# A change to a kernel

A Trainium2 kernel in raw Bass. Each change is traced through the code before it is run; then its result is given, and at the end why.

## The inputs

From the reference program:

~~~python
kernel_name = 'mk_gnn_resnorm_d2_gnn_r8_9e4f00'
~~~

The reference program's inputs, by name, type and shape:

~~~text
x: float32 [1250, 768]
src: int32 [20000]
dst: int32 [20000]
edge_weight1: float32 [20000, 1]
L0_gnn_W_ah: float32 [768, 768]
L0_gnn_b_ah: float32 [768]
L0_gnn_W0: float32 [768, 768]
L0_gnn_a_src0: float32 [4, 192]
L0_gnn_a_dst0: float32 [4, 192]
L0_gnn_b0: float32 [768]
L0_gnn_W1: float32 [768, 768]
L0_gnn_a_src1: float32 [4, 192]
L0_gnn_a_dst1: float32 [4, 192]
L0_gnn_b1: float32 [768]
L0_gnn_W2: float32 [768, 768]
L0_gnn_a_src2: float32 [4, 192]
L0_gnn_a_dst2: float32 [4, 192]
L0_gnn_b2: float32 [768]
L0_gnn_W_out: float32 [2304, 768]
L0_gnn_b_out: float32 [768]
L1_gnn_W1: float32 [768, 2048]
L1_gnn_a1_src: float32 [4, 512]
L1_gnn_a1_dst: float32 [4, 512]
L1_gnn_b1: float32 [2048]
L1_gnn_W2: float32 [2048, 768]
L1_gnn_a2_src: float32 [1, 768]
L1_gnn_a2_dst: float32 [1, 768]
L1_gnn_b2: float32 [768]
~~~

## The kernel

This version passes the check below. Parts that the changes do not touch are left out, as marked.

~~~python
import concourse.bass as bass
from concourse import mybir
from contextlib import ExitStack
F32 = mybir.dt.float32
F32R = mybir.dt.float32r
BF16 = mybir.dt.bfloat16
U16 = mybir.dt.uint16
I16 = mybir.dt.int16
I32 = mybir.dt.int32
ALU = mybir.AluOpType
ACT = mybir.ActivationFunctionType
AX = mybir.AxisListType
N = 1250
D = 768
E = 20000
T = 125
NT = N // T
KD = D // 128
RUN = 4
ER = E // (RUN * T)
# ... lines 21 to 26 stand in the diff
HC0 = C0 + 2
H1, C1 = 4, 512
HALF1 = C1 // 2
DH = N // 2
# ... lines 31 to 45 left out
        sb = lambda name, shape, dt: ctx.enter_context(nc.sbuf_tensor(f"{name}_{n}", shape, dt))
        pb = lambda name, shape: ctx.enter_context(nc.psum_tensor(f"{name}_{n}", shape, F32))
        sems = []
        def sem(name):
            sems.append(nc.alloc_semaphore(f"{name}_{n}"))
            return sems[-1]
# ... lines 52 to 68 left out
        self.eng, self.sem, self.n = eng, sem, 0
# ... lines 70 to 73 left out
def counts_and_x1(nc, core, src, dst, x, w_ah, b_ah, w_gat, a_gat):
    ident, CT, G, x1T = core.ident, core.CT, core.G, core.x1T
    BT = 2 * T
    NB = NT // 2
    CH = [(0, 418), (418, 416), (834, 416)]
    with ExitStack() as ctx:
        sb, pb, sem = core.tools(ctx)
        dst_ends = sb("dst_ends", [ER, 2], F32)
        edge_col = sb("edge_col", [T, 2, RUN, 2 * ER], F32)
        tile_lo = sb("tile_lo", [NT, 2], F32)
        tile_lo_i = sb("tile_lo_i", [NT, 1], I32)
        run_no_i = sb("run_no_i", [NT, ER], I32)
        meets = sb("meets", [NT, 3, ER], F32)
# ... lines 87 to 89 left out
        node_no = sb("node_no", [T, N], I16)
        src_hot = sb("src_hot", [T, RUN, N], BF16)
        dst_hot = sb("dst_hot", [T, RUN, T], BF16)
        BY_DVE = RUN // 2
# ... lines 94 to 99 stand in the diff
        count_row = sb("count_row", [T, N], F32)
        edge_f = count_row[0:ER, 0:2 * RUN * T].rearrange("p (a e) -> p a e", a=2)
        w_raw = core.G_room[:, NT - 3:NT, :].rearrange("p t n -> p (t n)")[:, 0:4 * D].bitcast(F32).rearrange("p (a d) -> p a d", a=2)
        w_hi = sb("w_hi", [128, KD, D], F32R)
        w_lo = sb("w_lo", [128, KD, D], F32R)
        bias = sb("bias_ah", [128, KD], F32)
        x_in = core.first_room[0:T, 0:2 * D].rearrange("p (a d) -> p a d", a=2)
        xT_hi = sb("xT_hi", [128, KD, BT], F32R)
        xT_lo = sb("xT_lo", [128, KD, BT], F32R)
        x1_f = sb("x1_f", [128, 2, 2 * BT], F32)
        edge_i = x1_f[0:ER].rearrange("p a n -> p (a n)")[:, 0:2 * RUN * T].bitcast(I32).rearrange("p (a e) -> p a e", a=2)
# ... lines 111 to 117 stand in the diff
        steps = sem("steps")
        edges_turned = sem("edges_turned")
        cols_ready = sem("cols_ready")
        ranges_ready = sem("ranges_ready")
# ... lines 122 to 126 left out
        one_set = sem("one_set")
# ... lines 128 to 130 left out
        row_staged = sem("row_staged")
        mask_done = sem("mask_done")
# ... lines 133 to 141 left out
        x1_hi_done = sem("x1_hi_done")
        x1_lo_done = sem("x1_lo_done")
        weighed = ScoreWeights(nc, sb, sem, "wa0_by", 1, PAIR, 3, CONVS * H0 // 2 * KD, KD, 2, room=core.first_room[:, 2 * D:])
# ... lines 145 to 152 stand in the diff
                if k >= 2:
                    sp.wait_ge(w_split, 2 * (k - 1))
                sp.dma_start(w_raw[:, k % 2, :], w_ah[k * 128:(k + 1) * 128, :]).then_inc(w_in[k % 2], 16)
            for b in range(1, NB):
# ... lines 157 to 159 left out
        def _(pool):
            pool.iota(node_no[:], [[1, N]], base=0, channel_multiplier=0).then_inc(consts, 1)
            pool.iota(tile_lo_i[:], [[0, 1]], base=0, channel_multiplier=T).then_inc(consts, 1)
            pool.iota(run_no_i[:], [[1, ER]], base=0, channel_multiplier=0).then_inc(consts, 1)
# ... lines 164 to 167 left out
            for m in (band, ident_b, zeros_b):
                pool.memset(m[:], 0.0).then_inc(consts, 1)
            pool.wait_ge(consts, 6)
            pool.affine_select(out=ident_b[:], in_=ident_b[:], compare_op=ALU.not_equal, fill=1.0, base=0,
                               pattern=[[-1, T]], channel_multiplier=1).then_inc(consts, 1)
# ... lines 173 to 178 stand in the diff
                pool.wait_ge(w_split, 2 * k + 1)
                pool.tensor_tensor(w_lo[:, k, :], w_raw[:, k % 2, :], w_hi[:, k, :].bitcast(F32),
                                   ALU.subtract).then_inc(w_split, 1)
            weighed.loads(pool, lambda n: w_gat[n // KD, n % KD * 128:(n % KD + 1) * 128, :].rearrange("p (u c) -> p u c", u=1),
                          lambda g: a_gat[g:g + 1].rearrange("o a c -> o (a c)").broadcast_to([128, 2 * PAIR]))
        @block.vector
# ... lines 185 to 200 stand in the diff
            step(v.scalar_tensor_tensor(meets[:, 1, :], run_no_i[:], float(-ER), meets[:, 0, :], ALU.add, ALU.mult))
            step(v.scalar_tensor_tensor(meets[:, 2, :], run_no_i[:], 1.0, meets[:, 0, :], ALU.add, ALU.mult))
            step(v.tensor_reduce(out=range_f[:, 2:3], in_=meets[:, 1, :], axis=AX.X, op=ALU.min))
# ... lines 204 to 217 stand in the diff
                        at = bass.ds(first + j, 1)
                        hot = v.tensor_scalar(src_hot[:, h, :], node_no[:], edge_col[:, 0, h, at], None, ALU.is_equal)
                        if h < BY_DVE:
# ... lines 221 to 230 stand in the diff
            def rest_of_x(b, g):
                dve.wait_ge(xhi_done, b * 3 + (g + 1))
                v.tensor_tensor(xT_lo[:, 2 * g:2 * g + 2, :],
                                p_x[:, g % 2, 0:2 * BT].rearrange("p (k n) -> p k n", k=2),
                                xT_hi[:, 2 * g:2 * g + 2, :].bitcast(F32), ALU.subtract).then_inc(xlo_done, 1)
            def rest_of_x1(b, g):
                dve.wait_ge(x1_hi_done, b * 3 + (g + 1))
                at = bass.ds(b * BT, BT)
# ... lines 239 to 265 stand in the diff
                first = act.value_load(range_i[0:1, 0, bass.ds(t, 1)], min_val=0, max_val=ER - 1)
                count = act.value_load(range_i[0:1, 1, bass.ds(t, 1)], min_val=1, max_val=ER)
                before = act.value_load(range_i[0:1, 2, bass.ds(t, 1)], min_val=0, max_val=ER * NT)
                with act.Fori(0, count) as j:
                    at = bass.ds(first + j, 1)
                    for h in range(BY_ACT):
                        act.wait_ge(dst_ready, (before + j) * BY_ACT + (h + 1))
                        nc.scalar.activation(apart[:, h, :], node_no[:, bass.ds(t * T, T)], ACT.Square,
                                             bias=edge_col[:, 1, BY_DVE + h, at], scale=-1.0).then_inc(dst_apart, 1)
                    for h in range(BY_ACT):
                        act.wait_ge(dst_apart, (before + j) * BY_ACT + (h + 1))
                        act.wait_ge(hot_free, (before + j) * RUN + (BY_DVE + h + 1))
                        nc.scalar.activation(dst_hot[:, BY_DVE + h, :], apart[:, h, :], ACT.Relu, bias=one_col[:], scale=-1.0).then_inc(dst_ready, 1)
            def stage_row(t):
                act.wait_ge(counted, t + 1)
                act.wait_ge(mask_done, t + 1)
                act.wait_ge(row_turned, t * 3 + 1)
# ... lines 283 to 288 stand in the diff
                    act.wait_ge(row_turned, t * 3 + (i + 2))
                    nc.scalar.activation(CT[:, 4 * i:4 * i + k, bass.ds(t * T, T)],
                                         p_turn[0:T, i, 0:k * T].rearrange("p (k q) -> p k q", q=T),
                                         ACT.Copy).then_inc(ct_done, 1)
            def round_x(b, g):
                act.wait_ge(x_turned, b * 3 + (g + 1))
                nc.scalar.activation(xT_hi[:, 2 * g:2 * g + 2, :],
                                     p_x[:, g % 2, 0:2 * BT].rearrange("p (k n) -> p k n", k=2),
                                     ACT.Copy).then_inc(xhi_done, 1)
            def keep_x1(b, g):
# ... lines 299 to 305 left out
                for m in range(2):
                    last = nc.scalar.activation(x1_f[:, g % 2, m * BT:(m + 1) * BT], p_x[:, (g + 1) % 2, m * BT:(m + 1) * BT],
                                                ACT.Relu, bias=bias[:, 2 * g + m:2 * g + m + 1])
                last.then_inc(x1_relu, 1)
                act.wait_ge(x1_relu, b * 3 + (g + 1))
                nc.scalar.activation(x1T[0][:, 2 * g:2 * g + 2, bass.ds(b * BT, BT)],
                                     x1_f[:, g % 2, :].rearrange("p (k n) -> p k n", k=2),
                                     ACT.Copy).then_inc(x1_hi_done, 1)
            round_x(0, 0)
            round_x(0, 1)
            for b in range(NB):
# ... lines 317 to 322 stand in the diff
                stage_row(b * 2 + 1)
                keep_x1(b, 1)
                keep_x1(b, 2)
# ... lines 326 to 331 stand in the diff
        def _(pe):
# ... lines 333 to 344 stand in the diff
            for a in range(2):
                nc.tensor.matmul(p_turn[0:1, 2, a * NT:(a + 1) * NT], range_f[:, a:a + 1], ident[0:NT, 0:NT], start=True, stop=True)
            nc.tensor.matmul(p_turn[0:1, 2, 2 * NT:3 * NT], range_f[:, 1:2], later[:], start=True, stop=True).then_inc(ranges_turned, 1)
            nc.tensor.sem_inc(hot_free, RUN)
            nc.tensor.sem_inc(row_turned, 1)
            nc.tensor.sem_inc(ct_done, 1)
            def count(t):
                count_ = pe.value_load(range_i[0:1, 1, bass.ds(t, 1)], min_val=1, max_val=ER)
                before = pe.value_load(range_i[0:1, 2, bass.ds(t, 1)], min_val=0, max_val=ER * NT)
                for i, (a, w) in enumerate(CH):
                    nc.tensor.matmul(p_count[:, i, 0:w], ident_b[:], band[:, bass.ds(t * -T + (N - T + a), w)],
                                     start=True, stop=False, skip_group_check=True)
                with pe.Fori(0, count_) as j:
                    for h in range(RUN):
                        pe.wait_ge(hot_ready, (before + j) * RUN + (h + 1))
                        if h >= BY_DVE:
                            pe.wait_ge(dst_ready, (before + j) * BY_ACT + (h - BY_DVE + 1 + BY_ACT))
                        for i, (a, w) in enumerate(CH):
                            last = nc.tensor.matmul(p_count[:, i, 0:w], dst_hot[:, h, :], src_hot[:, h, a:a + w],
                                                    start=False, stop=False, skip_group_check=True)
                        last.then_inc(hot_free, 1)
                nc.tensor.matmul(p_count[:, 0, 0:2], zeros_b[:], src_hot[:, 0, 0:2], start=False, stop=True,
                                 skip_group_check=True).then_inc(counted, 1)
            def turn_row(t):
                pe.wait_ge(row_staged, t + 1)
                pe.wait_ge(ct_done, t * 3 + 1)
                for i in range(3):
                    for k in range(4 if i < 2 else 2):
                        q = 4 * i + k
                        last = nc.tensor.transpose(p_turn[0:T, i, k * T:k * T + T], count_row[:, q * T:q * T + T],
                                                   ident[0:T, 0:T])
                    last.then_inc(row_turned, 1)
            def turn_x(b, g):
# ... lines 378 to 386 left out
                for k in (2 * g, 2 * g + 1):
                    for i in range(2):
                        last = nc.tensor.transpose(p_x[:, g % 2, (k % 2) * BT + i * T:(k % 2) * BT + (i + 1) * T],
                                                   x_in[:, i, k * 128:(k + 1) * 128], ident[0:T, 0:T])
# ... lines 391 to 441 left out
class ScoreWeights:
    def __init__(self, nc, sb, sem, name, units, width, ring, chunks, per_vector, heads, slots=2, room=None):
# ... lines 444 to 472 left out
    def reduce(self, dve, n, out):
# ... lines 474 to 477 left out
        for j in range(self.heads):
            for kind in range(2):
# ... lines 480 to 483 left out
                self.nc.vector.tensor_tensor_reduce(out=self.junk[:, i % 2], in0=self.w[:, n % self.ring, :, cols],
                                                    in1=self.a[:, g % self.slots, :, kind, cols], scale=1.0, scalar=0.0,
                                                    op0=ALU.mult, op1=ALU.add, accum_out=out(kind, j)).then_inc(self.summed, 1)
def project(nc, core, xT, w, wa, h_rows, score_rows, width, col_src, u_col, v_col):
# ... lines 488 to 492 left out
    R = 2 * heads
    HG = 4
    GROUPS = heads // HG
    CH = [(0, 418), (418, 416), (834, 416)]
    ident, G = core.ident, core.G
    with ExitStack() as ctx:
        sb, pb, sem = core.tools(ctx)
# ... lines 500 to 510 left out
        most = sb("most", [T, HG, NT], F32)
# ... lines 512 to 527 left out
        maxed = sem("maxed")
# ... lines 529 to 544 left out
        def _(sp):
            def load_w(i):
                for u in range(2):
                    q = i * 2 + u
                    wait_apart(sp, split_done, q + 1)
                    sp.dma_start(w_raw[:, u, :, :], w[bass.ds(q, 1)].rearrange("o (k p) c -> p (o k) c", p=128)).then_inc(w_in[u], 16)
# ... lines 551 to 558 left out
            def store(i, heads_to_load):
                for u in range(2):
                    if i == iters - 1 and u:
                        load_first_head()
                    for part_no in range(2):
# ... lines 564 to 568 left out
                        if j < heads_to_load:
                            wait_apart(sp, maxed, i * (HG * NT) + ((j + 1) * NT + 2))
# ... lines 571 to 592 left out
        def _(pool):
# ... lines 594 to 598 left out
            for i in range(iters):
                for u in range(2):
                    pool.wait_ge(hi_done, i * 2 + (u + 1))
                    pool.tensor_tensor(w_lo[:, u, :, :], w_raw[:, u, :, :],
                                       w_hi[:, u, :, :].bitcast(F32), ALU.subtract).then_inc(split_done, 1)
        @block.vector
        def _(dve):
            v = nc.vector
            v.sem_inc(maxed, 2)
# ... lines 608 to 610 left out
            v.tensor_tensor(wa_lo[:], wa_flat, wa_hi[:].bitcast(F32), ALU.subtract).then_inc(wa_split, 1)
# ... lines 612 to 615 left out
            v.tensor_scalar(col_src[1][:, 0:heads, :], score[:, 0], SLOPE, None, ALU.mult)
            def maxima(q):
                for h in range(HG):
                    wait_apart(dve, row_in[h % 2], q * 64 + 32 * (h // 2 + 1))
# ... lines 620 to 626 stand in the diff
                dve.wait_ge(max_steps, q * 4 + 1)
                dve.wait_ge(maxed, q * (HG * NT) + (HG * NT + 2))
                v.tensor_tensor(tmp[:], most[:], dst_now[:], ALU.add).then_inc(max_steps, 1)
                dve.wait_ge(max_steps, q * 4 + 2)
                v.scalar_tensor_tensor(tmp2[:], tmp[:], SLOPE, tmp[:], ALU.mult, ALU.max).then_inc(max_steps, 1)
                dve.wait_ge(max_steps, q * 4 + 3)
                v.tensor_tensor(u_col[:, hs, :], dst_now[:], tmp2[:], ALU.subtract)
                v.scalar_tensor_tensor(v_col[:, hs, :], dst_now[:], SLOPE, tmp2[:], ALU.mult, ALU.subtract).then_inc(max_steps, 1)
# ... lines 635 to 639 left out
        def _(act):
# ... lines 641 to 644 left out
            for q in range(2):
                act.wait_ge(w_in[q], 16)
                a.activation(w_hi[:, q, :, :], w_raw[:, q, :, :], ACT.Copy).then_inc(hi_done, 1)
            act.wait_ge(rows_summed, 1)
            for b, (at, n) in enumerate(CH):
                last = a.activation(rows[:, at:at + n], p_r[:, b, 0:n], ACT.Copy)
# ... lines 651 to 658 left out
            def round_w(q):
                if q < 2 * iters:
                    act.wait_ge(w_in[q % 2], q // 2 * 16 + 16)
                    act.wait_ge(h_summed, (q + 1) * NT)
                    a.activation(w_hi[:, q % 2, :, :], w_raw[:, q % 2, :, :], ACT.Copy).then_inc(hi_done, 1)
            for i in range(iters):
                for u in range(2):
                    for t in range(NT):
                        if t == 2 and i + u:
                            round_w(2 * i + u + 1)
                        if (i, u, t) == (iters - 1, 0, 4):
                            act.wait_ge(first_turned, 1)
                            a.activation(turned_first[:], p_s[0:HG * NT, 0:2 * T].rearrange("p (a q) -> p a q", a=2), ACT.Copy).then_inc(first_kept, 1)
# ... lines 672 to 677 left out
                        a.activation(h_out[:, t // NH, t % NH, :, 0:cw],
                                     p_h[:, (u * NT + t) % 4, 0:width].rearrange("p (g c) -> p g c", g=per),
                                     ACT.Copy).then_inc(h_kept, 1)
            for kind in range(2):
                act.wait_ge(uv_turned, kind + 1)
                a.activation(turned_uv[:, kind, :], p_s[0:heads * NT, 0:T], ACT.Copy).then_inc(uv_kept, 1)
        @block.tensor
        def _(pe):
# ... lines 686 to 716 left out
            for kind, col in enumerate((u_col, v_col)):
                if kind:
                    pe.wait_ge(uv_kept, kind)
                nc.tensor.transpose(p_s[0:heads * NT, 0:T], col[:, 0:heads, :].rearrange("p h t -> p (h t)"),
                                    ident[0:T, 0:T]).then_inc(uv_turned, 1)
def aggregate_layer0(nc, core, h_rows, col_src, bias, turned_rows, w2, a2, w_out):
    ident, CT = core.ident, core.CT
# ... lines 724 to 728 left out
    RING = 4
    with ExitStack() as ctx:
        sb, pb, sem = core.tools(ctx)
# ... lines 732 to 770 left out
        def _(sp):
            sp.dma_start(b_col[:], bias).then_inc(bias_in, 16)
# ... lines 773 to 803 left out
        def _(act):
# ... lines 805 to 820 left out
            def keep(i, c):
                act.wait_ge(turned, i * CW + (c + 1 + CW))
                wait_apart(act, stored[c], i * 16 + 16)
                for b, k in ((0, 4), (1, 4), (2, 2)):
                    last = a.activation(out_f[:, c, 4 * b * T:(4 * b + k) * T], p_t[:, b, 0:k * T], ACT.Relu,
                                        bias=b_col[:, bass.ds(i, 1), c])
                last.then_inc(out_ready, 1)
            def body(i, first):
                for g in range(STEPS):
# ... lines 830 to 836 left out
                    for kind in range(2):
                        last = a.activation(e[:, g % RING, kind, :], uv[hh][:, kind, :], ACT.Exp,
                                            bias=col_src[kind][:, bass.ds(i * 2 + hh, 1), s])
# ... lines 840 to 921 left out
def project_layer1(nc, core, xT, x2_rows, w, wa, h_rows, score_rows, col_src, u_col, v_col):
    ident, G = core.ident, core.G
    UNITS = w.shape[0]
    heads = wa.shape[3]
    R = 2 * heads
# ... lines 927 to 933 left out
    with ExitStack() as ctx:
        sb, pb, sem = core.tools(ctx)
# ... lines 936 to 946 left out
        most = sb("most", [T, heads, NT], F32)
# ... lines 948 to 967 left out
        maxed = sem("maxed")
# ... lines 969 to 985 left out
        def _(sp):
# ... lines 987 to 990 left out
            def load_row(h):
                if h >= 2:
                    sp.wait_ge(maxed, (h - 1) * NT)
# ... lines 994 to 1023 left out
        def _(pool):
            for q in range(1, UNITS):
# ... lines 1026 to 1028 left out
                pool.tensor_tensor(w_lo[:, q % 2, :, 0:HALF1], unit(q), w_hi[:, q % 2, :, 0:HALF1].bitcast(F32), ALU.subtract).then_inc(w_split, 1)
        @block.scalar
        def _(act):
            a = nc.scalar
            def round_w(q):
# ... lines 1034 to 1036 left out
                a.activation(w_hi[:, q % 2, :, 0:HALF1], unit(q), ACT.Copy).then_inc(w_rounded, 1)
            def round_x(i):
                t = SEQ[i]
                for j, (k, ks) in enumerate(TURNS):
                    m = 2 * i + j
                    act.wait_ge(x_turned, m + 1)
                    a.activation(xT[0][:, k:k + ks, t * T:(t + 1) * T],
                                 p_r[:, m % 3, 0:ks * T].rearrange("p (k q) -> p k q", q=T), ACT.Copy).then_inc(x_rounded, 1)
            def spread_rows():
                act.wait_ge(rows_turned, 1)
                a.activation(rows[:], p_s[0:heads * NT, 0:T], ACT.Copy).then_inc(rows_kept, 1)
# ... lines 1048 to 1056 left out
            for n in range(TILES):
# ... lines 1058 to 1068 left out
                a.activation(h_out[:, t // NH, t % NH, 0, :], p_h[:, n % 4, 0:HALF1], ACT.Copy).then_inc(h_rounded, 1)
                if n == UV_AT + 5:
                    act.wait_ge(uv_turned, 1)
                    a.activation(turned_uv[:], p_s[0:heads * NT, 0:2 * T].rearrange("p (a q) -> p a q", a=2), ACT.Copy).then_inc(uv_kept, 1)
# ... lines 1073 to 1076 left out
        def _(dve):
# ... lines 1078 to 1081 left out
            v.tensor_tensor(wa_lo, wa_flat, wa_hi.bitcast(F32), ALU.subtract).then_inc(wa_split, 1)
            def rest_of_x(i):
                t = SEQ[i]
                for j, (k, ks) in enumerate(TURNS):
                    m = 2 * i + j
                    at = slice(t * T, (t + 1) * T)
                    dve.wait_ge(x_rounded, m + 1)
                    v.tensor_tensor(xT[1][:, k:k + ks, at], p_r[:, m % 3, 0:ks * T].rearrange("p (k q) -> p k q", q=T),
                                    xT[0][:, k:k + ks, at].bitcast(F32), ALU.subtract).then_inc(x_split, 1)
            def spread_scores():
                dve.wait_ge(score_kept, NT)
                v.tensor_copy(col_src[0][:, 0:heads, :], score[:, 0])
                v.tensor_scalar(col_src[1][:, 0:heads, :], score[:, 0], SLOPE, None, ALU.mult)
            def maximum(m):
                h, t = divmod(m, NT)
                if m == 0:
                    dve.wait_ge(mask_in, 32)
                if t == 0:
                    dve.wait_ge(row_in[h % 2], 32 * (h // 2 + 1))
# ... lines 1101 to 1107 stand in the diff
                dve.wait_ge(max_steps, 1)
                v.scalar_tensor_tensor(tmp2[:], tmp[:], SLOPE, tmp[:], ALU.mult, ALU.max).then_inc(max_steps, 1)
                dve.wait_ge(max_steps, 2)
                v.tensor_tensor(u_col[:, 0:heads, :], score[:, 1], tmp2[:], ALU.subtract)
                v.scalar_tensor_tensor(v_col[:, 0:heads, :], score[:, 1], SLOPE, tmp2[:], ALU.mult, ALU.subtract).then_inc(max_steps, 1)
            for i in range(TURNED_FIRST):
                rest_of_x(i)
                if i == 0:
                    dve.wait_ge(w_rounded, 1)
                    v.tensor_tensor(w_lo[:, 0, :, 0:HALF1], unit(0), w_hi[:, 0, :, 0:HALF1].bitcast(F32), ALU.subtract).then_inc(w_split, 1)
            for n in range(TILES):
                q, i = divmod(n, NT)
                t = SEQ[i]
                if n + TURNED_FIRST < NT:
                    rest_of_x(n + TURNED_FIRST)
# ... lines 1123 to 1128 left out
                v.tensor_tensor(h_out[:, t // NH, t % NH, 1, :], p_h[:, n % 4, 0:HALF1],
                                h_out[:, t // NH, t % NH, 0, :].bitcast(F32), ALU.subtract).then_inc(h_split, 1)
# ... lines 1131 to 1135 left out
        def _(pe):
            def turn_x(i):
                if i >= X2_KEPT:
                    pe.wait_ge(x_loaded[i - X2_KEPT], 32)
                for j, (k, ks) in enumerate(TURNS):
# ... lines 1141 to 1143 left out
                    for c in range(ks):
                        last = nc.tensor.transpose(p_r[:, m % 3, c * T:(c + 1) * T],
                                                   x2_tile(i)[:, (k + c) * 128:(k + c + 1) * 128], ident[0:T, 0:T])
                    last.then_inc(x_turned, 1)
            def turn_scores():
                pe.wait_ge(score_kept, NT)
                nc.tensor.transpose(p_s[0:heads * NT, 0:T], score[:, 0].rearrange("p h t -> p (h t)"), ident[0:T, 0:T]).then_inc(rows_turned, 1)
# ... lines 1151 to 1180 left out
def aggregate_layer1(nc, core, h_rows, col_src, bias, turned_rows, w_next):
    CT = core.CT
# ... lines 1183 to 1188 left out
    RING = 6
    PER = CW + 1
    with ExitStack() as ctx:
        sb, pb, sem = core.tools(ctx)
# ... lines 1193 to 1230 left out
        def _(sp):
# ... lines 1232 to 1248 left out
            sp.dma_start(b_col[:], bias).then_inc(bias_in, 16)
# ... lines 1250 to 1270 left out
        def _(act):
            a = nc.scalar
            act.wait_ge(ones_set, 1)
            a.activation(ones[:], ones_f[:], ACT.Copy).then_inc(ones_set, 1)
            act.wait_ge(bias_in, 16)
            a.activation(b_minus[:], b_col[:], ACT.Copy, scale=-1.0).then_inc(bias_in, 16)
            act.wait_ge(bias_in, 32)
            def round_p(g):
# ... lines 1279 to 1282 left out
                a.activation(p_hi[:, g % RING, 0:w], e[:, g % RING, 0, 0:w], ACT.Copy).then_inc(p_hi_ready, 1)
            def elu_exp(n, c):
# ... lines 1285 to 1291 left out
                a.activation(o, z[:, n % 2, c, 0:w], ACT.Relu, bias=b_minus[:, i, c:c + 1], scale=-1.0).then_inc(elu_low, 1)
                act.wait_ge(elu_low, k)
                a.activation(o, o, ACT.Exp, scale=-1.0).then_inc(elu_exped, 1)
                act.wait_ge(elu_exped, k)
                a.activation(o, o, ACT.Copy, bias=-1.0).then_inc(elu_less, 1)
            for g in range(STEPS_ALL):
# ... lines 1298 to 1307 left out
                for kind in range(2):
                    last = a.activation(e[:, g % RING, kind, 0:w], uv[i % 2][:, kind, at:at + w], ACT.Exp,
                                        bias=col_src[kind][:, i, s:s + 1])
# ... lines 1311 to 1373 left out
        def _(pe):
            pe.wait_ge(ones_set, 2)
            def bank_is_free(n, c):
                before = n * PER + c - 8
# ... lines 1378 to 1421 left out
def project_out_layer0(nc, core, turned_rows, w, x, bias, x2_rows, w1, a1):
    KH = KO // 2
    CW = D // 2
    SLOTS = X2_KEPT
# ... lines 1426 to 1428 left out
    with ExitStack() as ctx:
        sb, pb, sem = core.tools(ctx)
# ... lines 1431 to 1512 left out
        def _(act):
# ... lines 1514 to 1523 left out
            def normalization(t):
# ... lines 1525 to 1527 left out
                a.activation(y[:, t % SLOTS, :], y[:, t % SLOTS, :], ACT.Identity, scale=better[:, t:t + 1],
                             bias=shift[:, t:t + 1]).then_inc(normed, 1)
# ... lines 1530 to 1546 left out
        def _(dve):
# ... lines 1548 to 1554 left out
            def leave(t):
                now = y[:, t % SLOTS, :]
# ... lines 1557 to 1577 left out
                v.tensor_tensor(tmp[:, col], inv[:, col], inv[:, col], ALU.mult).then_inc(ln_steps, 1)
                dve.wait_ge(ln_steps, 5 * t + 2)
                v.scalar_tensor_tensor(tmp[:, col], tmp[:, col], -0.5, var[:, col], ALU.mult, ALU.mult).then_inc(ln_steps, 1)
                dve.wait_ge(ln_steps, 5 * t + 3)
                v.scalar_tensor_tensor(better[:, col], tmp[:, col], 1.5, inv[:, col], ALU.add, ALU.mult).then_inc(ln_steps, 1)
                dve.wait_ge(ln_steps, 5 * t + 4)
                v.scalar_tensor_tensor(shift[:, col], moments[:, t, 0:1], -1.0, better[:, col], ALU.mult, ALU.mult).then_inc(ln_steps, 1)
# ... lines 1585 to 1621 left out
def project_out_layer1(nc, core, turned_rows, w, out_rows, bias, wa2, score_rows, col_src, uv_next):
    ident, G = core.ident, core.G
# ... lines 1624 to 1627 left out
    ALL = len(PIECES)
    LAST = [PIECES.index((t, 1)) for t in range(NT)]
    with ExitStack() as ctx:
        sb, pb, sem = core.tools(ctx)
# ... lines 1632 to 1646 left out
        most = sb("most2", [T, NT], F32)
# ... lines 1648 to 1656 left out
        maxed = sem("maxed2")
# ... lines 1658 to 1708 left out
        def _(act):
            a = nc.scalar
            def round_w(half, part):
# ... lines 1712 to 1717 left out
                a.activation(w_hi[:, part * KP:(part + 1) * KP, 0:CW], raw(part), ACT.Copy).then_inc(w_rounded, 1)
            def round_f(m):
# ... lines 1720 to 1724 left out
                a.activation(f_hi[:, m % 2], f_raw[:, m % 2], ACT.Copy).then_inc(f_hi_done, 1)
            for half in range(2):
                first = half * ALL
                round_f(first)
                for part in range(0, 4):
                    round_w(half, part)
                round_f(first + 1)
                for part in range(4, 6):
                    round_w(half, part)
                round_f(first + 2)
                for part in range(6, 8):
                    round_w(half, part)
                for n in range(3, ALL):
                    round_f(first + n)
        @block.vector
        def _(dve):
            v = nc.vector
            step = Chain(dve, wa_steps)
            step(v.tensor_copy(w_hi[:, :, CW:], wa2[:]))
            step(v.tensor_tensor(w_lo[:, :, CW:], wa2[:], w_hi[:, :, CW:].bitcast(F32), ALU.subtract))
            def rest_of_f(m):
                dve.wait_ge(f_hi_done, m + 1)
                v.tensor_tensor(f_lo[:, m % 2], f_raw[:, m % 2], f_hi[:, m % 2].bitcast(F32), ALU.subtract).then_inc(f_lo_done, 1)
            def rest_of_w(half, part):
                ks = slice(part * KP, (part + 1) * KP)
                dve.wait_ge(w_rounded, half * PARTS + part + 1)
                v.tensor_tensor(w_lo[:, ks, 0:CW], raw(part), w_hi[:, ks, 0:CW].bitcast(F32), ALU.subtract).then_inc(w_split, 1)
            def leave(half, t):
# ... lines 1753 to 1756 left out
                v.tensor_tensor(out_rows[:, t, cols], p_y[:, t % 2, 0:CW], b_row[:, cols], ALU.add)
# ... lines 1758 to 1761 left out
            def maximum(t):
                if t == 0:
                    dve.wait_ge(row_in, 32)
# ... lines 1765 to 1771 stand in the diff
                step(v.tensor_tensor(tmp[:], most[:], score[:, 1], ALU.add))
                step(v.scalar_tensor_tensor(tmp2[:], tmp[:], SLOPE, tmp[:], ALU.mult, ALU.max))
                v.tensor_tensor(uv[:, 0], score[:, 1], tmp2[:], ALU.subtract)
                step(v.scalar_tensor_tensor(uv[:, 1], score[:, 1], SLOPE, tmp2[:], ALU.mult, ALU.subtract))
            def beside(half, t):
                if half == 0:
                    return
                if t == 1:
                    dve.wait_ge(y_left, NT)
                    v.tensor_copy(col_src[0][:, 0, :], score[:, 0])
                    v.tensor_scalar(col_src[1][:, 0, :], score[:, 0], SLOPE, None, ALU.mult)
# ... lines 1783 to 1794 left out
            for half in range(2):
                first = half * ALL
                for part in range(2, 4):
                    rest_of_w(half, part)
                rest_of_f(first + 1)
                for part in range(4, 6):
                    rest_of_w(half, part)
                rest_of_f(first + 2)
                for part in range(6, 8):
                    rest_of_w(half, part)
                rest_of_f(first + 3)
# ... lines 1806 to 1818 left out
        def _(pe):
            pe.wait_ge(wa_steps, 2)
            for m in range(2 * ALL):
# ... lines 1822 to 1834 left out
                if half and n == 3:
                    nc.tensor.transpose(p_s[0:2 * NT, 0:T], score[:].rearrange("p a t -> p (a t)"), ident[0:T, 0:T]).then_inc(turned_done, 1)
                if half and n == 2 * 7 + 1:
                    pe.wait_ge(steps, 3)
                    pe.wait_ge(turned_kept, 1)
                    nc.tensor.transpose(p_s[0:2 * NT, 0:T], uv[:].rearrange("p a t -> p (a t)"), ident[0:T, 0:T]).then_inc(turned_done, 1)
def aggregate_last(nc, core, h2, uv, col_src, x2_rows, out):
    CT = core.CT
    PIECE = D // 3
    STEPS = 2 * NT
    RING = 4
# ... lines 1846 to 1851 left out
    with ExitStack() as ctx:
        sb, pb, sem = core.tools(ctx)
# ... lines 1854 to 1906 left out
        def _(act):
            a = nc.scalar
            def round_p(g):
# ... lines 1910 to 1912 left out
                a.activation(p_hi[:, g % NT, :], e[:, g % RING, 0, :], ACT.Copy).then_inc(p_hi_ready, 1)
            for g in range(STEPS):
                part, s = divmod(g, NT)
                if part == 0:
                    a.activation(h_hi[:, s, :], h2[:, s, :], ACT.Copy).then_inc(h_hi_done, 1)
                if g >= RING:
                    act.wait_ge(p_split, g - RING + 1)
                for kind in range(2):
                    last = a.activation(e[:, g % RING, kind, :], uv[:, kind, part * DH:(part + 1) * DH], ACT.Exp,
                                        bias=col_src[kind][:, 0, s:s + 1])
# ... lines 1923 to 1927 left out
            for q, group in enumerate(GROUPS):
# ... lines 1929 to 1932 left out
                for t in group:
                    low = 0 if n < SPLIT_FROM else D // 2
                    a.activation(y2[:, t, low:], y2[:, t, low:], ACT.Identity, scale=better[:, t:t + 1],
                                 bias=shift[:, t:t + 1]).then_inc(normed, 1)
                    n += 1
        @block.vector
        def _(dve):
            v = nc.vector
            v.memset(ones[:], 1.0).then_inc(ones_set, 1)
            def rest_of_h(s):
                dve.wait_ge(h_hi_done, s + 1)
                v.tensor_tensor(h_lo[:, s, :], h2[:, s, :], h_hi[:, s, :].bitcast(F32), ALU.subtract).then_inc(h_split, 1)
            def rest_of_p(g):
                dve.wait_ge(p_hi_ready, g + 1)
                v.tensor_tensor(p_lo[:, g % NT, :], e[:, g % RING, 0, :], p_hi[:, g % NT, :].bitcast(F32),
                                ALU.subtract).then_inc(p_split, 1)
            def add(g):
# ... lines 1950 to 1952 left out
                before = e[:, (g - 1) % RING, 0, :] if s == 1 else acc[:, part, :]
# ... lines 1954 to 1956 left out
                v.tensor_tensor(acc[:, part, :], before, e[:, g % RING, 0, :], ALU.add).then_inc(added, 1)
# ... lines 1958 to 2078 left out
        core = Core(nc)
        core.uv_rows = dram("uv_rows", [2, CONVS * H0 * NT, T])
        sb, _, sem = core.tools(ctx)
        core.ident = sb("ident", [128, 128], F32)
        core.wa1 = sb("wa1", [128, KD, 2, H1], F32)
        core.wa2 = sb("wa2", [128, K1, 2], F32)
        core.mask_rows = nc.dram_tensor("mask_rows", [T, NT * N], BF16, kind="Internal").ap()
        core.CT = sb("CT", [T, NT, N], U16)
        core.G_room = sb("G", [128, NT, N], BF16)
        core.G = core.G_room[0:T]
        cols = [sb(f"col{i}", [T, CONVS * H0, NT], F32) for i in range(4)]
        core.ident_ready = sem("ident_ready")
        core.turned0_stored = [sem(f"turned0_stored{c}") for c in range(PAIR // 128)]
        core.turned1_stored = [[sem(f"turned1_stored{n}{c}") for c in range(C1 // 128)] for n in range(2)]
        core.w_first_in = sem("w_first_in")
        core.f_first_in = sem("f_first_in")
# ... lines 2095 to 2161 left out
~~~

## The check

Each version is built for the chip and then run in the instruction-level simulator with its race detector on. The run must end, and the outputs must be finite and agree with the reference within bounds. A version can fail by a data race, a semaphore race, a deadlock, NaN or inf, wrong values, a read of memory that it has not written, or a refusal by the build. The simulator fills memory that was never written with NaN and refuses most reads of bytes that still belong to an earlier tile.

## Change 1, to the kernel above

~~~diff
--- before.py
+++ after.py
@@ -21,6 +21,8 @@
 SLOPE = 0.2
 EPS = 1e-5
 NO_EDGE = -3e38
+NO_EDGE_POWER = 88.0
+PER_EDGE = -200.0
 H0, C0 = 4, 192
 CONVS = 3
 PAIR = 2 * C0
@@ -94,6 +96,7 @@
         BY_ACT = RUN - BY_DVE
         apart = sb("dst_apart", [T, BY_ACT, T], BF16)
         one_col = sb("one_col", [T, 1], F32)
+        power_col = sb("power_col", [T, 1], F32)
         band = sb("band", [T, 2 * N - T], BF16)
         ident_b = sb("ident_b", [T, T], BF16)
         zeros_b = sb("zeros_b", [T, T], BF16)
@@ -111,7 +114,10 @@
         p_count = pb("p_count", [T, 3, 512])
         p_turn = pb("p_turn", [128, 3, 512])
         p_x = pb("p_x", [128, 2, 512])
-        edges_in = sem("edges_in")
+        dst_in = sem("dst_in")
+        src_in = sem("src_in")
+        src_kept = sem("src_kept")
+        ends_turned = sem("ends_turned")
         w_in = [sem(f"w_in{i}") for i in range(2)]
         bias_in = sem("bias_in")
         consts = sem("consts")
@@ -145,8 +151,8 @@
         block = ctx.enter_context(nc.Block())
         @block.sync
         def _(sp):
-            sp.dma_start(edge_i[:, 0, :], src.rearrange("(p e) -> p e", e=RUN * T)).then_inc(edges_in, 16)
-            sp.dma_start(edge_i[:, 1, :], dst.rearrange("(p e) -> p e", e=RUN * T)).then_inc(edges_in, 16)
+            sp.dma_start(edge_i[:, 1, :], dst.rearrange("(p e) -> p e", e=RUN * T)).then_inc(dst_in, 16)
+            sp.dma_start(edge_i[:, 0, :], src.rearrange("(p e) -> p e", e=RUN * T)).then_inc(src_in, 16)
             dma_in_two(sp, x_in, rows_of(x)[:, 0:2, :], x_loaded)
             sp.dma_start(bias[:], b_ah).then_inc(bias_in, 16)
             for k in range(KD):
@@ -173,6 +179,7 @@
             pool.affine_select(out=band[:], in_=band[:], compare_op=ALU.not_equal, fill=1.0, base=N - T,
                                pattern=[[-1, 2 * N - T]], channel_multiplier=1).then_inc(consts, 1)
             pool.memset(one_col[:], 1.0).then_inc(one_set, 1)
+            pool.memset(power_col[:], NO_EDGE_POWER).then_inc(one_set, 1)
             for k in range(KD):
                 pool.wait_ge(w_in[k % 2], 16 * (k // 2 + 1))
                 pool.tensor_copy(w_hi[:, k, :], w_raw[:, k % 2, :]).then_inc(w_split, 1)
@@ -185,16 +192,14 @@
         def _(dve):
             v = nc.vector
             step = Chain(dve, steps)
-            dve.wait_ge(edges_in, 32)
-            step(v.tensor_copy(edge_f, edge_i))
+            dve.wait_ge(dst_in, 16)
+            step(v.tensor_copy(edge_f[:, 1, :], edge_i[:, 1, :]))
             step(v.tensor_reduce(out=dst_ends[:, 0:1], in_=edge_f[:, 1, :], axis=AX.X, op=ALU.min))
             step(v.tensor_reduce(out=dst_ends[:, 1:2], in_=edge_f[:, 1, :], axis=AX.X, op=ALU.max))
-            dve.wait_ge(edges_turned, 1)
-            v.tensor_copy(edge_col[:, :, :, 0:ER],
-                          p_turn[0:T, 0, 0:2 * RUN * ER].rearrange("p (a b c) -> p a b c", a=2, b=RUN)).then_inc(cols_ready, 1)
             dve.wait_ge(consts, 3)
             step(v.tensor_copy(tile_lo[:, 0:1], tile_lo_i[:]))
             step(v.tensor_scalar(tile_lo[:, 1:2], tile_lo[:, 0:1], float(T), None, ALU.add))
+            dve.wait_ge(ends_turned, 1)
             least, most = (p_turn[0:NT, 1, a * ER:(a + 1) * ER] for a in range(2))
             step(v.tensor_scalar(meets[:, 0, :], most, tile_lo[:, 0:1], None, ALU.is_ge))
             step(v.scalar_tensor_tensor(meets[:, 0, :], least, tile_lo[:, 1:2], meets[:, 0, :], ALU.is_lt, ALU.mult))
@@ -204,14 +209,19 @@
             step(v.tensor_reduce(out=range_f[:, 3:4], in_=meets[:, 2, :], axis=AX.X, op=ALU.max))
             step(v.tensor_scalar(range_f[:, 0:1], range_f[:, 2:3], float(ER), float(ER - 1), ALU.add, ALU.min))
             v.tensor_scalar(range_f[:, 1:2], range_f[:, 3:4], range_f[:, 0:1], 1.0, ALU.subtract, ALU.max).then_inc(ranges_found, 1)
+            dve.wait_ge(edges_turned, 1)
+            v.tensor_copy(edge_col[:, :, :, 0:ER],
+                          p_turn[0:T, 0, 0:2 * RUN * ER].rearrange("p (a b c) -> p a b c", a=2, b=RUN)).then_inc(cols_ready, 1)
             dve.wait_ge(ranges_turned, 1)
             v.tensor_copy(range_i[:], p_turn[0:1, 2, 0:3 * NT].rearrange("p (a n) -> p a n", a=3)).then_inc(ranges_ready, 1)
             dve.wait_ge(ranges_ready, 1)
             dve.wait_ge(cols_ready, 1)
-            def one_hots(t):
+            def registers(t):
                 first = dve.value_load(range_i[0:1, 0, bass.ds(t, 1)], min_val=0, max_val=ER - 1)
                 count = dve.value_load(range_i[0:1, 1, bass.ds(t, 1)], min_val=1, max_val=ER)
                 before = dve.value_load(range_i[0:1, 2, bass.ds(t, 1)], min_val=0, max_val=ER * NT)
+                return first, count, before
+            def one_hots(t, first, count, before):
                 with dve.Fori(0, count) as j:
                     for h in range(RUN):
                         dve.wait_ge(hot_free, (before + j) * RUN + (h + 1))
@@ -221,10 +231,6 @@
                             hot = v.tensor_scalar(dst_hot[:, h, :], node_no[:, bass.ds(t * T, T)], edge_col[:, 1, h, at],
                                                   None, ALU.is_equal)
                         hot.then_inc(hot_ready, 1)
-            def mask(t):
-                dve.wait_ge(row_staged, t + 1)
-                v.tensor_scalar(G[:, bass.ds(t, 1), :], count_row[:].rearrange("p (o n) -> p o n", o=1),
-                                0.0, NO_EDGE, ALU.is_equal, ALU.mult).then_inc(mask_done, 1)
             def score_weights(t):
                 for n in range(weighed.chunks * t // NT, weighed.chunks * (t + 1) // NT):
                     weighed.reduce(dve, n, lambda kind, j: core.wa0[:, n % KD, kind, n // KD * 2 + j:n // KD * 2 + j + 1])
@@ -239,27 +245,31 @@
                 v.tensor_tensor(x1T[1][:, 2 * g:2 * g + 2, at],
                                 x1_f[:, g % 2, :].rearrange("p (k n) -> p k n", k=2),
                                 x1T[0][:, 2 * g:2 * g + 2, at].bitcast(F32), ALU.subtract).then_inc(x1_lo_done, 1)
-            rest_of_x(0, 0)
+            now = registers(0)
             for b in range(NB):
-                one_hots(b * 2)
-                rest_of_x(b, 1)
-                rest_of_x(b, 2)
+                one_hots(2 * b, *now)
+                now = registers(2 * b + 1)
+                for g in range(3):
+                    rest_of_x(b, g)
+                if b:
+                    rest_of_x1(b - 1, 1)
+                    rest_of_x1(b - 1, 2)
                 score_weights(2 * b)
-                mask(b * 2)
+                one_hots(2 * b + 1, *now)
+                if b + 1 < NB:
+                    now = registers(2 * b + 2)
                 rest_of_x1(b, 0)
-                one_hots(b * 2 + 1)
                 score_weights(2 * b + 1)
-                mask(b * 2 + 1)
-                rest_of_x1(b, 1)
-                rest_of_x1(b, 2)
-                if b + 1 < NB:
-                    rest_of_x(b + 1, 0)
+            rest_of_x1(NB - 1, 1)
+            rest_of_x1(NB - 1, 2)
         @block.scalar
         def _(act):
             nc.scalar.sem_inc(mask_done, 1)
+            act.wait_ge(src_in, 16)
+            nc.scalar.activation(edge_f[:, 0, :], edge_i[:, 0, :], ACT.Copy).then_inc(src_kept, 1)
             act.wait_ge(bias_in, 16)
             nc.scalar.sem_inc(dst_ready, BY_ACT)
-            act.wait_ge(one_set, 1)
+            act.wait_ge(one_set, 2)
             act.wait_ge(cols_ready, 1)
             act.wait_ge(ranges_ready, 1)
             def dst_hots(t):
@@ -283,6 +293,9 @@
                 for i, (a, w) in enumerate(CH):
                     last = nc.scalar.activation(count_row[:, a:a + w], p_count[:, i, 0:w], ACT.Copy)
                 last.then_inc(row_staged, 1)
+            def mask(t):
+                act.wait_ge(row_staged, t + 1)
+                nc.scalar.activation(G[:, t, :], count_row[:], ACT.Exp, bias=power_col[:], scale=PER_EDGE).then_inc(mask_done, 1)
             def keep_turned(t):
                 for i in range(3):
                     k = 4 if i < 2 else 2
@@ -317,6 +330,7 @@
                 dst_hots(b * 2)
                 round_x(b, 2)
                 stage_row(b * 2)
+                mask(b * 2)
                 keep_x1(b, 0)
                 keep_turned(b * 2)
                 dst_hots(b * 2 + 1)
@@ -326,6 +340,7 @@
                 if b + 1 < NB:
                     round_x(b + 1, 0)
                 keep_turned(b * 2 + 1)
+                mask(b * 2 + 1)
                 if b + 1 < NB:
                     round_x(b + 1, 1)
         @block.tensor
@@ -333,12 +348,14 @@
             pe.wait_ge(core.ident_ready, 2)
             pe.wait_ge(steps, 3)
             for a in range(2):
-                for h in range(RUN):
-                    nc.tensor.transpose(p_turn[0:T, 0, (RUN * a + h) * ER:(RUN * a + h + 1) * ER],
-                                        edge_f[:, a, h * T:h * T + T], ident[0:ER, 0:ER])
-            for a in range(2):
                 last = nc.tensor.transpose(p_turn[:, 1, a * ER:(a + 1) * ER],
                                            dst_ends[:, a:a + 1].broadcast_to([ER, 128]), ident[0:ER, 0:ER])
+            last.then_inc(ends_turned, 1)
+            pe.wait_ge(src_kept, 1)
+            for a in range(2):
+                for h in range(RUN):
+                    last = nc.tensor.transpose(p_turn[0:T, 0, (RUN * a + h) * ER:(RUN * a + h + 1) * ER],
+                                               edge_f[:, a, h * T:h * T + T], ident[0:ER, 0:ER])
             last.then_inc(edges_turned, 1)
             pe.wait_ge(later_ready, 2)
             pe.wait_ge(ranges_found, 1)
@@ -620,7 +637,7 @@
                     for t in range(NT):
                         wait_apart(dve, maxed, q * (HG * NT) + (h * NT + t + 1))
                         v.tensor_tensor_reduce(out=junk[:, t % 2, :], in0=src_row[:, h % 2, :], in1=G[:, t, :], scale=1.0,
-                                               scalar=NO_EDGE, op0=ALU.add, op1=ALU.max,
+                                               scalar=NO_EDGE, op0=ALU.subtract, op1=ALU.max,
                                                accum_out=most[:, h, t:t + 1]).then_inc(maxed, 1)
                 hs = bass.ds(q * HG, HG)
                 v.tensor_copy(dst_now[:], score[:, 1, hs, :]).then_inc(max_steps, 1)
@@ -1101,7 +1118,7 @@
                 if m >= 2:
                     dve.wait_ge(maxed, m - 1)
                 v.tensor_tensor_reduce(out=junk[:, m % 2, :], in0=src_row[:, h % 2, :], in1=G[:, t, :], scale=1.0,
-                                       scalar=NO_EDGE, op0=ALU.add, op1=ALU.max, accum_out=most[:, h, t:t + 1]).then_inc(maxed, 1)
+                                       scalar=NO_EDGE, op0=ALU.subtract, op1=ALU.max, accum_out=most[:, h, t:t + 1]).then_inc(maxed, 1)
             def spread():
                 dve.wait_ge(maxed, heads * NT)
                 v.tensor_tensor(tmp[:], most[:], score[:, 1], ALU.add).then_inc(max_steps, 1)
@@ -1765,7 +1782,7 @@
                 if t >= 2:
                     dve.wait_ge(maxed, t - 1)
                 v.tensor_tensor_reduce(out=junk_b[:, t % 2, :], in0=src_row, in1=G[:, t, :], scale=1.0, scalar=NO_EDGE,
-                                       op0=ALU.add, op1=ALU.max, accum_out=most[:, t:t + 1]).then_inc(maxed, 1)
+                                       op0=ALU.subtract, op1=ALU.max, accum_out=most[:, t:t + 1]).then_inc(maxed, 1)
             def spread_maxima():
                 step = Chain(dve, steps)
                 dve.wait_ge(maxed, NT)
~~~

### Trace

1. Hunks in order.
- Constants: `NO_EDGE_POWER = 88.0`, `PER_EDGE = -200.0`.
- `power_col` [T, 1] F32 is added.
- `edges_in` is replaced by `dst_in` and `src_in`; `src_kept` and `ends_turned` are new.
- SP loads dst first, each half on its own semaphore.
- Pool sets `power_col`, a second increment of `one_set`.
- DVE converts only `edge_f[:, 1]`, waits on `ends_turned` for the ranges, and copies `edge_col` later.
- `one_hots` is split into `registers` and the loop; DVE `mask` goes; the DVE order changes.
- ScalarE converts `edge_f[:, 0]`, waits for `one_set` 2, and gains `mask` (Exp into `G`) at two places.
- PE turns `dst_ends` (bank 1 of `p_turn`) before the edges (bank 0).
- Three maxima use `ALU.subtract`.

2. Load and conversion. ER = 20000/500 = 40. `edge_f` is `count_row[0:40, 0:1000]`, and its halves are columns 0:500 and 500:1000. DVE waits `dst_in` 16 and writes the second half; ScalarE waits `src_in` 16 and writes the first. The bytes are disjoint. Each semaphore has one DMA, so 16 means that all data landed. ScalarE reads int32 and writes fp32, SBUF to SBUF, with values below 1250, which are exact.

3. Does PE still see all of `edge_f`? The chain steps are copy, min and max, so `pe.wait_ge(steps, 3)` covers `edge_f[:, 1]` and `dst_ends`. `pe.wait_ge(src_kept, 1)` covers the other half. The edge transposes follow both waits.

4. PSUM banks at the start. PE writes bank 1 twice, and `last.then_inc(ends_turned, 1)` sits on the second transpose; matmuls complete in program order. DVE reads bank 1 after `dve.wait_ge(ends_turned, 1)`. Meanwhile PE writes bank 0, a different bank. After `ranges_found` PE writes bank 2 while DVE may read bank 0 under `edges_turned`. The PSUM page of the Trainium skill puts collisions at bank and quadrant, so none occurs here.

5. Is there a start-up cycle? PE needs `src_kept`, and ScalarE gives it after a DMA, before it waits on `cols_ready`. DVE needs `ends_turned`, which PE gives before waiting on `src_kept`. PE then needs `ranges_found`, which DVE gives before waiting on `edges_turned`. No engine waits for a later item of another. `one_set` reaches 2 from two unconditional Pool memsets, and the wait asks for the full total, so neither memset can be missed.

6. Reuse of aliased bytes. `stage_row(0)` overwrites `count_row` after `counted` 1, which PE gives after the edge transposes. `x1_f` overlays `edge_i`. DVE's read of it precedes `steps` 3, ScalarE's own read precedes `src_kept`, PE waited for both, and `keep_x1(0, 0)` follows `counted`. Both reads are closed.

7. `count_row` and `mask`. t = 0: `stage_row` waits `mask_done` 1 (the seed), then `row_staged` becomes 1; `mask(0)` waits for 1 and gives `mask_done` 2. t = 1: `stage_row` waits 2, and `mask(1)` comes after `keep_turned(1)`. t = 2: it waits 3, given by `mask(1)` earlier on the queue. t = 9: `mask(9)` is last. PE reads the row concurrently, which is harmless, and `row_turned` t*3+1 guards the overwrite. The DVE wait on `row_staged` left together with its read.

8. `w_raw` overlays `G_room` tiles 7 to 9. Could `mask(7)` overwrite weights still in use? `mask(7)` comes after `keep_x1(0, g)` on ScalarE. The x1 products need every `w_hi` and `w_lo` piece, so Pool's last read of `w_raw` lies behind them. `mask(0)` touches tile 0 only. The x1 product lines are left out, but it is a product over all KD pieces.

9. Mask values. Count 0: exp(88) = 1.65e38, below the bf16 maximum near 3.39e38. Count 1: exp(-112), about 2e-49, which is zero or negligible beside a score. Count 2: exp(-312) = 0. The operation becomes source minus G. Non-edges become about -1.65e38, above the start value -3e38 but far below any score. The band gives each row a diagonal edge, so a real maximum exists. All three printed maxima are changed, and subtraction takes `in0` minus `in1`. `power_col` covers 125 partitions, as `count_row` does, and is set before use by `act.wait_ge(one_set, 2)`.

10. Registers. t = 0 is loaded before the loop, 1 after `one_hots(0)`, 2 after `one_hots(1)`, and 9 after `one_hots(8)`; the guard `b + 1 < NB` stops 10. Each triple belongs to the following call. Thirty loads remain thirty. `range_i` is ready by `dve.wait_ge(ranges_ready, 1)`.

11. DVE order against x. `rest_of_x(b, 0)` is now behind `one_hots(2b)`. `turn_x(b, 2)` reuses bank 0 and so needs that read finished. Suspicion: does PE turn (b, 2) before `count(2b)`? If so, PE waits for DVE and DVE waits for `hot_free`, a cycle. The PE loop is left out. ScalarE's order is `dst_hots(b * 2)`, `round_x(b, 2)`, `stage_row(b * 2)`, and the rounds for g = 0 and 1 stand before the hots. That matches a PE order of turns 0 and 1, count, turn 2. The printed lines show no cycle, yet do not exclude one.

12. Overwrite of `xT_lo`. For b = 1, `rest_of_x(1, 0)` may run before `rest_of_x1(0, 1)`. It waits `xhi_done` 4, from `round_x(1, 0)`, which follows `keep_x1(0, 2)` on ScalarE. That call consumed the last x1 product of pair 0, so PE has read the old `xT_lo`.

13. `x1_f` slots are 0, 1, 0 per pair. `keep_x1(b, 2)` needs `x1_lo_done` 3b+1: `rest_of_x1(b, 0)` stands after `one_hots(2b+1)` and before `one_hots(2b+2)`, so no cycle. `keep_x1(b, 0)` needs 3b, from `rest_of_x1(b-1, 2)`, which DVE reaches before `one_hots(2b+1)`, again without a cycle. Middle trip b = 2: the needed value is 6, the two moved calls supply 5 and 6, and then pair 2 gives 7. The last trip's values 14 and 15 come from the two calls after the loop. The guarding waits in `keep_x1` are in left-out lines. With a wait looser than 3b, the old DVE order alone would have protected slot 0; nothing printed says that it is looser.

14. `score_weights` stays in ascending order, and its loads depend on Pool and `summed`, not on the moved calls. `x1_lo_done` and `xlo_done` each remain in ascending (b, g) order, so their thresholds keep their meaning.

15. Weighing. No printed line leads to a fault. The two open places are the hidden PE position of `turn_x(b, 2)` (a hang) and the hidden `x1_f` wait (a race), in that order. The riskiest new access is ScalarE's write of `G[:, t, :]` over `w_raw` and from `count_row`; its row is closed by `act.wait_ge(row_staged, t + 1)`, and its overlay by the earlier `keep_x1`. The forecast is a pass.

Verdict before the run: it passes the check (chance of passing: 77 in 100).

### Result

The version failed with a data race.

~~~text
RaceCondition: Single-core race (core 0)
WRITE(src_hot_3) without proper synchronization with prior op READ(src_hot_3) which is PE instruction #205, but this WRITE is only synchronized with PE instructions through #195.
Prior Instruction I-2777 :  PE Matmult out=[dt.float32@p_count_3_set:[[1536, 125], [1, 2]]] in=[dt.bfloat16@src_hot_3_set:[[5000, 125], [1, 2]], dt.bfloat16@zeros_b_3_set:[[125, 125], [1, 125]]] start_tensor_calc=False stop_tensor_calc=True tile_size=(128, 128) tile_position=(0, 0)  update:S[counted_3]++1
Current Instruction I-537 : DVE TensorScalarPtr out=[dt.bfloat16@src_hot_3_set:[[5000, 125], [1, 1250]]] in=[dt.int16@node_no_3_set:[[1250, 125], [1, 1250]], dt.float32@edge_col_3_set:R[DVE_tmp_542][[640, 125], [1, 1]]] op0=AluOpType.is_equal reverse0=False op1=AluOpType.bypass reverse1=False apply_transpose=False is_tensor_scalar_addr=False is_scalar_tensor_tensor=False is_tensor_tensor_scan=False negate_second_output=False 
~~~

## Trying a fix

The closing matmul of `count(t)` (PE #205) reads `src_hot[:, 0, 0:2]` and increments only `counted`. DVE's next `one_hots` overwrites slot 0 after waiting for `before * RUN + 1` on `hot_free`. With the seed of RUN, that counts through slot 0 of the previous tile's last trip: #195. Slots 1 to 3 take nine more matmuls, #196 to #204, so #205 is uncovered. Previously `mask(t)` on DVE waited for `row_staged`, which follows `counted`; deleting that wait, noted in step 7, together with the new DVE order, exposed the read. A repair must order that read or remove it. Its values are irrelevant because the stationary operand is zero, so two columns of `zeros_b` serve; waiting for `counted` on DVE would reinstate a dependency that the change removed. The other printed `src_hot` and `dst_hot` reads are covered by `hot_free`.

~~~diff
--- before.py
+++ after.py
@@ -381,5 +381,5 @@
                                                     start=False, stop=False, skip_group_check=True)
                         last.then_inc(hot_free, 1)
-                nc.tensor.matmul(p_count[:, 0, 0:2], zeros_b[:], src_hot[:, 0, 0:2], start=False, stop=True,
+                nc.tensor.matmul(p_count[:, 0, 0:2], zeros_b[:], zeros_b[:, 0:2], start=False, stop=True,
                                  skip_group_check=True).then_inc(counted, 1)
             def turn_row(t):
~~~

The closing matmul still adds zero and signals `counted`, but no longer reads a recycled slot. `zeros_b` has 125 columns, is already an operand there and gains no later writer in the printed code. No count or space changes. DVE may now start the next tile before the row is staged, so a hidden wait in `keep_x1` or the hidden PE order could still reveal another race or a hang; the printed orders make a pass likely. Chance of passing: 83 in 100.

The patched version passed the check.

The pass confirms that with `zeros_b[:, 0:2]` as the moving operand the reported race is gone and no further fault shows; the patched version was not run on a chip. It cures the fault: the closing matmul no longer touches `src_hot`, and its product is still zero. No wait is added, so no overlap or part of the change is given up. The printed code shows no second place to mend.

## Why change 1 failed

The rule, from the message, is that a write must be ordered after a prior read. Before the change, DVE's `mask(t)` stood between two `one_hots` calls, and its wait ordered the closing read of one tile before the next tile's writes. The unordered pair is likely an odd tile and the next even one.

On a chip (not run) the stationary operand `zeros_b` makes the product zero for old or new 0/1 values, so by the code only the checker objects.

The trace in hindsight. Step 7 stopped short: "The DVE wait on `row_staged` left together with its read." The sentence itself is true, but the step took the wait to protect only the mask's read of `count_row`. The wait also carried `counted` to DVE, ahead of the next writes of `src_hot`. No step worked through `hot_free` across two tiles, although `count` and the seed `nc.tensor.sem_inc(hot_free, RUN)` are printed. Step 10 followed the register triples between the same calls without asking what still ordered the buffers.

Step 15's "No printed line leads to a fault" is therefore false. It named a hidden PE position and a hidden `x1_f` wait as the open places and ranked the `G` write as the riskiest access; the message bears out none of the three. The count of `mask_done` in step 7 and the exponentials in step 9 hold.

To carry over. When a change moves work with its wait to another engine, list every access of another engine that the wait transitively ordered before the old engine's later conflicting accesses, and check that each is still ordered or is gone. Include reads issued after the last increment of the buffer's own free semaphore, such as a closing matmul that signals only `counted`.
